# A change to a kernel

A Trainium2 kernel in raw Bass. Each change is traced through the code before it is run; then its result is given, and at the end why.

## The inputs

From the reference program:

~~~python
kernel_name = 'mk_lm_tower_d1_tok_ids1024_r4_60df3b'
~~~

The reference program's inputs, by name, type and shape:

~~~text
x: int32 [1, 2048]
L0_tok_emb_table: float32 [8000, 256]
L0_tok_Wq: float32 [6, 8, 32, 256]
L0_tok_Wk: float32 [6, 8, 32, 256]
L0_tok_Wv: float32 [6, 8, 32, 256]
L0_tok_Wo: float32 [6, 256, 256]
L0_tok_ff_w1: float32 [6, 1024, 256]
L0_tok_ff_b1: float32 [6, 1024]
L0_tok_ff_w2: float32 [6, 256, 1024]
L0_tok_ff_b2: float32 [6, 256]
L0_tok_ln1_w: float32 [6, 256]
L0_tok_ln1_b: float32 [6, 256]
L0_tok_ln2_w: float32 [6, 256]
L0_tok_ln2_b: float32 [6, 256]
L0_attn_Wq: float32 [256, 1024]
L0_attn_Wk: float32 [256, 1024]
L0_attn_Wv: float32 [256, 1024]
L0_attn_Wo: float32 [1024, 256]
L0_attn_bo: float32 [256]
L0_attn_P: float32 [64, 64]
L0_ffn_sg: float32 [704, 256]
L0_ffn_su: float32 [704, 256]
L0_ffn_sd: float32 [256, 704]
L0_ffn_rg: float32 [7, 704, 256]
L0_ffn_ru: float32 [7, 704, 256]
L0_ffn_rd: float32 [7, 256, 704]
L0_ffn_wr: float32 [7, 256]
L0_ffn_rb: float32 [7]
~~~

## The kernel

This version passes the check below. Parts that the changes do not touch are left out, as marked.

~~~python
from contextlib import ExitStack
import numpy as np
import concourse.bass as bass
from concourse import mybir
F32 = mybir.dt.float32
F32R = mybir.dt.float32r
I32 = mybir.dt.int32
U32 = mybir.dt.uint32
ALU = mybir.AluOpType
ACT = mybir.ActivationFunctionType
AX = mybir.AxisListType
RMAX = bass.bass_isa.ReduceOp.max
ds = bass.ds
P = 128
T = 2048
NT = T // P
D = 256
KD = D // P
NL = 6
F = 1024
FC = F // P
GT = 4
NG = NT // GT
GN = GT * P
V = 8000
H = 16
DH = 64
HD = H * DH
NP = H // 2
HALF = HD // 2
HH = H // 2
PW = P + 2
NE = 7
FI = 704
FIC = 6
FH = FI // 2
NR = 2 * T // P + NE
NU = NT + NR
ND = P
MU = T // P
EW = KD * FI * 2 + FIC * D
COLV = FC + 4 * KD
LN_EPS = 1e-5
EPS = 1e-4
DN = DH ** -0.25
LG = 4
def build(nc, d, out):
    ctx = ExitStack()
    with ctx:
        def sem(name):
            return ctx.enter_context(nc.semaphore(name))
        def allocator(stack):
            return lambda name, shape, dt=F32: stack.enter_context(nc.sbuf_tensor(name, shape, dt))
        def beneath(*specs):
            stack = ExitStack()
            made = [allocator(stack)(name, shape, F32R) for name, shape in specs]
            stack.close()
            return made if len(made) > 1 else made[0]
        bank = [ctx.enter_context(nc.psum_tensor(f"bank{i}", [P, 512], F32)) for i in range(8)]
        slots_x = nc.dram_tensor("slots_x", (NR * P, D), F32, kind="Internal").ap()
        slots_a = nc.dram_tensor("slots_a", (NR * P, 1), I32, kind="Internal").ap()
        y_tok = nc.dram_tensor("y_tok", (2 * T + ND, D), F32, kind="Internal").ap()
        sb = allocator(ctx)
# ... lines 64 to 75 left out
        sb = allocator(both)
# ... lines 77 to 113 left out
        def rows(n):
            at[0] += n
            return rows_mem[:, at[0] - n:at[0]]
# ... lines 117 to 126 left out
        sb = allocator(phase)
# ... lines 128 to 135 left out
        def low_part(name, shape):
            low = ExitStack()
            whole = allocator(low)(name + "r", shape)
            low.close()
            return whole, sb(name + "l", shape, F32R)
# ... lines 141 to 152 left out
        sb = allocator(phase)
        wpkh = beneath(("wpkh", [P, KD, HD]))
        kp = [sb(f"kp{i}", [P, HD]) for i in range(2)]
        vx = [sb("vx0", [P, NP, PW])]
        sb("gap", [P, 288])
        ddk = sb("ddk", [P, NT * HD])
        vx.append(sb("vx1", [P, NP, PW]))
        phase.close()
        phase = ExitStack()
        sb = allocator(phase)
        ctxs = sb("ctxs", [P, NP, P])
        kcol = sb("kcol", [P, NP])
        kcb = sb("kcb", [P, NP, P])
        ctxT = sb("ctxT", [P, NP, P])
        kcum = sb("kcum", [P, HD])
        cmat = sb("cmat", [P, NP, D])
        qsq = [sb(f"qsq{i}", [P, HALF]) for i in range(2)]
        qd = [sb(f"qd{i}", [P, HALF]) for i in range(2)]
        qe = [sb(f"qe{i}", [P, HALF]) for i in range(2)]
        ekc = sb("ekc", [P, 2 * HH])
        qp = [sb(f"qp{i}", [P, HALF]) for i in range(2)]
        qT = [sb(f"qT{i}", [P, 4, P]) for i in range(2)]
        qs = sb("qs", [P, 4, HH])
        qr = sb("qr", [P, 2, HH])
        phase.close()
        both.close()
        sb = allocator(ctx)
        wall = sb("wall", [P, NE * EW])
        lg = sb("lg", [P, NT, 8])
        pr = sb("pr", [P, NT, 8])
        rsm = sb("rsm", [P, 3, NT])
        top = sb("top", [P, NT, 8])
        idx = sb("idx", [P, NT, 8], U32)
        idxf = sb("idxf", [P, 2, NT])
        io8 = sb("io8", [P, MU])
        io8i = sb("io8i", [P, MU], I32)
        iou8 = sb("iou8", [P, MU])
        ioui = sb("ioui", [P, NR], I32)
# ... lines 191 to 232 left out
        z_done, s2_ok, ln2_step, std2 = sem("z_done"), sem("s2_ok"), sem("ln2_step"), sem("std2")
        hres_half, hres_ok = sem("hres_half"), sem("hres_ok")
        lnb_step, lnb_std, lnb_ok = sem("lnb_step"), sem("lnb_std"), sem("lnb_ok")
        wv_in, wo_in, wq_in, kc2_ok = sem("wv_in"), sem("wo_in"), sem("wq_in"), sem("kc2_ok")
        wkh_ok, wkl_ok, wvh_ok, wvl_ok = sem("wkh_ok"), sem("wkl_ok"), sem("wvh_ok"), sem("wvl_ok")
        wqh_ok, wql_ok, wpql_ok, qt_ok = sem("wqh_ok"), sem("wql_ok"), sem("wpql_ok"), sem("qt_ok")
        wp_done, wp_evac, wpkl_ok = sem("wp_done"), sem("wp_evac"), sem("wpkl_ok")
        ta2_done, ta2_evac, ta2_ok = sem("ta2_done"), sem("ta2_evac"), sem("ta2_ok")
        hnT_in = [sem(f"hnT_in{i}") for i in range(2)]
        k_done, kd_done, sq_ok, dg_ok, ddk_ok = sem("k_done"), sem("kd_done"), sem("sq_ok"), sem("dg_ok"), sem("ddk_ok")
        mx_step, mxa_ok, nmx_ok = sem("mx_step"), sem("mxa_ok"), sem("nmx_ok")
        z0_done, kset = sem("z0_done"), sem("kset")
        v_done, vx_ok, ke_ok, kp_ok, ctx_done = sem("v_done"), sem("vx_ok"), sem("ke_ok"), sem("kp_ok"), sem("ctx_done")
        ctxs_ok, ct_done, ct_ok, kc_done, kc_ok = sem("ctxs_ok"), sem("ct_done"), sem("ct_ok"), sem("kc_done"), sem("kc_ok")
        c_done, c_ok = sem("c_done"), sem("c_ok")
        q_done, qdd_done, qsq_ok, aq_step, qd_ok = sem("q_done"), sem("qdd_done"), sem("qsq_ok"), sem("aq_step"), sem("qd_ok")
        qe_ok, bq_step, qp_ok, tq_done, qT_ok = sem("qe_ok"), sem("bq_step"), sem("qp_ok"), sem("tq_done"), sem("qT_ok")
        o_done, h2_ok, bo_ok = sem("o_done"), sem("h2_ok"), sem("bo_ok")
        ln2p, ln2p_std, ln2p_ok = sem("ln2p"), sem("ln2p_std"), sem("ln2p_ok")
        rw_in, io_ok, rt_done, rT_ok, l_done = sem("rw_in"), sem("io_ok"), sem("rt_done"), sem("rT_ok"), sem("l_done")
        rt_step, pe_exp, hots_ok, cnt_done, slots_ok = sem("rt_step"), sem("pe_exp"), sem("hots_ok"), sem("cnt_done"), sem("slots_ok")
        zero_in, dump_in, scattered, ids_scattered = sem("zero_in"), sem("dump_in"), sem("scattered"), sem("ids_scattered")
        sa_in, sh_in, wall_in, pad_ok = sem("sa_in"), sem("sh_in"), sem("wall_in"), sem("pad_ok")
        xs_in = [sem(f"xs_in{i}") for i in range(2)]
        tu_done, xT1_ok, gu_done, sg_ok = sem("tu_done"), sem("xT1_ok"), sem("gu_done"), sem("sg_ok")
        h_ok, th_done, hhT_ok = sem("h_ok"), sem("th_done"), sem("hhT_ok")
        y_done, y_used = sem("y_done"), sem("y_used")
        y_out = [sem(f"y_out{i}") for i in range(2)]
        y_in = [sem(f"y_in{g}") for g in range(NT // LG)]
        f_step, yo_ok, o_out = sem("f_step"), sem("yo_ok"), sem("o_out")
        cbank = [6, 7, 3]
        cmat_bank = [6, 7, 4, 5]
        gub, thb, yb, xb, cb = [bank[0], bank[1], bank[4], bank[5]], [bank[2], bank[3]], bank[6], bank[7], bank[7]
        def token_bank(p):
            return bank[7 if p == 7 else p % 2]
        def normed_bank(i):
            return bank[(2 if i < 2 * (NG - 1) else 6) + i % 2]
        block = ctx.enter_context(nc.Block())
        def alone(eng):
            eng.sem_inc(waited, 1)
        @block.sync
        def _(sp):
# ... lines 275 to 301 left out
            def hnT_load(b, t):
                for part, whole in ((hnTh, hnh), (hnTl, hnl)):
                    sp.dma_start(part[b][:].rearrange("p a n -> p (a n)").bitcast(F32), whole[:, ds(t * D, D)].bitcast(F32))\
                        .then_inc(hnT_in[b], 16)
# ... lines 306 to 335 left out
            def xs_load(b, r):
                sp.dma_start(xs[b], slots_x[ds(r * P, P), :]).then_inc(xs_in[b], 16)
# ... lines 338 to 360 left out
        def _(pool):
# ... lines 362 to 374 left out
            pool.wait_ge(rows_in, 32)
            pool.tensor_tensor(ln1row[:, 1, :], ln1row[:, 1, :], ln1row[:, 2, :], ALU.add).then_inc(rows_ok, 1)
            pool.wait_ge(rows_ok, 1)
            def residual(l, n, b):
                pool.wait_ge(an_ok, n + 1)
                alone(pool)
                pool.tensor_tensor(ares[b][:], an[b][:],
                                   ln1row[:, 0, ds(l * D, D)].unsqueeze(1).to_broadcast([P, GT, D]), ALU.mult)\
                    .then_inc(ares_half, 1)
                pool.wait_ge(ares_half, n + 1)
                alone(pool)
                pool.tensor_tensor(ares[b][:], ares[b][:],
                                   ln1row[:, 1, ds(l * D, D)].unsqueeze(1).to_broadcast([P, GT, D]), ALU.add)\
                    .then_inc(ares_ok, 1)
# ... lines 389 to 391 left out
            def tower_output(g):
                hg = hres[:, g * GT * D:(g + 1) * GT * D].rearrange("p (t n) -> p t n", t=GT)
                pool.wait_ge(xn_ok, NL * NG + g + 1)
                pool.tensor_tensor(hg, xn[g][:], rowv[:, 0:1, :].to_broadcast([P, GT, D]), ALU.mult).then_inc(hres_half, 1)
                pool.wait_ge(hres_half, g + 1)
                pool.tensor_tensor(hg, hg, rowv[:, 1:2, :].to_broadcast([P, GT, D]), ALU.add).then_inc(hres_ok, 1)
            for u in range(NG):
                residual(NL - 1, (NL - 1) * NG + u, u % 2)
# ... lines 400 to 412 left out
            pool.tensor_tensor(hres[:].rearrange("p (t n) -> p t n", t=NT), hres[:].rearrange("p (t n) -> p t n", t=NT),
                               rowv[:, 2:3, :].to_broadcast([P, NT, D]), ALU.add).then_inc(bo_ok, 1)
            pool.wait_ge(wp_evac, 8)
            pool.tensor_tensor(wpql[:], wpq, wpqh[:], ALU.subtract).then_inc(wpql_ok, 1)
            pool.wait_ge(wvh_ok, 1)
            pool.tensor_tensor(wvl[:], wv[:], wvh[:], ALU.subtract).then_inc(wvl_ok, 1)
            pool.wait_ge(mx_step, 1)
            pool.partition_all_reduce(mxa[:], mx1[:], P, RMAX).then_inc(mxa_ok, 1)
            pool.wait_ge(wqh_ok, 1)
            pool.tensor_tensor(wql[:], wq[:], wqh[:], ALU.subtract).then_inc(wql_ok, 1)
            pool.wait_ge(kc_ok, 2)
            with pool.Fori(0, NT // 2) as i:
                for j in range(4):
                    pool.wait_ge(qe_ok, i * 4 + (j + 1))
                    pool.wait_ge(qp_ok, i * 4 + (j + 1))
                    pool.tensor_tensor(qt[j % 2], qe[j % 2][:], kcum[:, j % 2 * HALF:(j % 2 + 1) * HALF], ALU.mult)\
# ... lines 429 to 461 left out
        def _(pe):
            def mm_mix(l):
                pe.wait_ge(mix_in, l * 16 + 16)
                for ic in range(KD):
                    for jc in range(KD):
                        mm = pe.matmul(bank[2][:, ic * D:(ic + 1) * D], mixw[:, jc, ic * P:(ic + 1) * P],
                                       mixw[:, KD + jc, :], start=(jc == 0), stop=(jc == KD - 1))
                mm.then_inc(mm_done, 1)
            def turn_normed(i):
                pe.wait_ge(lnb_ok, i // 2 + 1)
                if i < 2:
                    pe.wait_ge(an_ok, NL * NG)
                elif i < 2 * (NG - 1):
                    pe.wait_ge(ta2_evac, i - 1)
                else:
                    pe.wait_ge(wp_evac, 8)
                for j in range(4):
                    t, c = 2 * i + j // 2, j % 2
                    mm = pe.transpose(normed_bank(i)[:, j * P:(j + 1) * P], hn[:, t * D + c * P:t * D + (c + 1) * P], ident[:])
                mm.then_inc(ta2_done, 1)
            def turn_x(n, g):
                pe.wait_ge(xn_ok, n + 1)
                for c in range(KD):
                    for t in range(GT):
                        mm = pe.transpose(bank[c][:, t * P:(t + 1) * P], xn[g][:, t, c * P:(c + 1) * P], ident[:])
                mm.then_inc(tx_done, 1)
            def turn_a(n, b):
                pe.wait_ge(an_ok, n + 1)
                for c in range(KD):
                    for t in range(GT):
                        mm = pe.transpose(bank[c][:, t * P:(t + 1) * P], an[b][:, t, c * P:(c + 1) * P], ident[:])
                mm.then_inc(ta_done, 1)
            def turn_z(n):
                pe.wait_ge(zt_ok, n * 2 + 2)
                for t in range(GT):
                    for c in range(KD):
                        at = t % 2 * D + c * P
                        mm = pe.transpose(bank[t // 2][:, at:at + P], zT[:, c, t * P:(t + 1) * P], ident[:])
                    if t % 2:
                        mm.then_inc(tz_done, 1)
            def mix(n):
                pe.wait_ge(xt_ok, n + 1)
                for t in range(GT):
                    for kc in range(KD):
                        mm = pe.matmul(bank[2 + t // 2][:, (t % 2) * D:(t % 2 + 1) * D], xT[:, kc, t * P:(t + 1) * P],
                                       mixT[:, kc, :], start=(kc == 0), stop=(kc == KD - 1))
                    if t % 2:
                        mm.then_inc(s_done, 1)
            def split_product(dst, parts, first, last):
                (wh, wl), (xh, xl) = parts
                pe.matmul(dst, wh, xh, start=first, stop=False)
                pe.matmul(dst, wh, xl, start=False, stop=False)
                return pe.matmul(dst, wl, xh, start=False, stop=last)
            def widen(l, n):
                pe.wait_ge(w1_ok, l + 1)
                pe.wait_ge(at_ok, n + 1)
                for c in range(FC):
                    if c >= 2:
                        pe.wait_ge(h_evac, n * FC + (c - 1))
                    for kc in range(KD):
                        cs = slice(c * P, (c + 1) * P)
                        mm = split_product(bank[4 + c % 2][:], ((w1h[:, kc, cs], w1l[:, kc, cs]), (aTh[:, kc, :], aTl[:, kc, :])),
                                           kc == 0, kc == KD - 1)
                    mm.then_inc(h_done, 1)
            def narrow(l, n, half):
                if half == 0:
                    pe.wait_ge(w2_ok, l + 1)
                for c in range(FC):
                    if half == 0:
                        pe.wait_ge(h_split, n * FC + (c + 1))
                    cs = slice(half * P, (half + 1) * P)
                    mm = split_product(bank[6 + half][:], ((w2h[:, c, cs], w2l[:, c, cs]), (hTh[:, c, :], hTl[:, c, :])),
                                       c == 0, c == FC - 1)
                mm.then_inc(z_done, 1)
# ... lines 536 to 600 left out
            def project(b, dst, w, hf, done):
                wh, wl = (x[:, :, hf * HALF:(hf + 1) * HALF] for x in w)
                for kc in range(KD):
                    mm = split_product(bank[dst][:], ((hnTh[b][:, kc, :], hnTl[b][:, kc, :]), (wh[:, kc, :], wl[:, kc, :])),
                                       kc == 0, kc == KD - 1)
                mm.then_inc(done, 1)
# ... lines 607 to 610 left out
            def key_pair(i):
                for b in range(2):
                    pe.wait_ge(hnT_in[b], i * 32 + 32)
                    for hf in range(2):
                        w = i * 4 + (2 * b + hf)
                        pe.wait_ge(sq_ok, w + 1)
                        project(b, 2 * hf, (wkh, wkl), hf, k_done)
                        pe.wait_ge(ddk_ok, w + 1)
                        project(b, 2 * hf + 1, (wpkh, wpkl), hf, kd_done)
# ... lines 620 to 622 left out
            with pe.Fori(1, NT // 2) as i:
                key_pair(i)
            pe.sem_inc(ctx_done, 2)
            pe.sem_inc(tq_done, 2)
            pe.wait_ge(ta2_evac, 2 * NG)
            pe.wait_ge(kset, 3)
# ... lines 629 to 638 left out
                        pe.wait_ge(vx_ok, i * 4 + (2 * b + hf + 1))
                        project(b, 4 + hf, (wvh, wvl), hf, v_done)
                for b in range(2):
                    pe.wait_ge(kp_ok, i * 2 + (b + 1))
                    pe.wait_ge(vx_ok, i * 4 + (2 * b + 4))
                    for p in range(NP):
                        mm = pe.matmul(bank[cbank[p // 3]][:, (p % 3) * PW:(p % 3 + 1) * PW], kp[b][:, p * P:(p + 1) * P],
                                       vx[b][:, p, :], start=False, stop=False, skip_group_check=True)
                    mm.then_inc(ctx_done, 1)
            def query(i, j):
                b, hf, w = j // 2 % 2, j % 2, i * 4 + j
                if hf == 0:
                    pe.wait_ge(hnT_in[b], i * 32 + 32 * (NT + 1 + j // 4))
                pe.wait_ge(qsq_ok, w + 1)
                project(b, 2 * hf, (wqh, wql), hf, q_done)
                pe.wait_ge(qd_ok, w + 1)
                project(b, 2 * hf + 1, (wpqh, wpql), hf, qdd_done)
            def turn_features(i, j):
                hf = j % 2
                pe.wait_ge(qp_ok, i * 4 + (j + 3))
                for p in range(4):
                    mm = pe.transpose(bank[4 + hf][:, p * P:(p + 1) * P], qp[hf][:, p * P:(p + 1) * P], ident[:])
                mm.then_inc(tq_done, 1)
            def attended(i, j):
                b, hf = j // 2 % 2, j % 2
                pe.wait_ge(qT_ok, i * 4 + (j + 1))
                if hf == 0:
                    pe.wait_ge(h2_ok, i * 2 + (j // 2 + 1))
                for p in range(4):
                    mm = pe.matmul(bank[6 + b][:, 0:D], qT[hf][:, p, :], cmat[:, hf * 4 + p, :],
                                   start=(hf == 0 and p == 0), stop=(hf == 1 and p == 3))
                if hf == 1:
                    mm.then_inc(o_done, 1)
# ... lines 672 to 706 left out
            def turn_r(p):
                pe.wait_ge(ln2p_ok, p + 2)
                if 2 <= p < 7:
                    pe.wait_ge(rT_ok, p - 1)
                for j in range(4):
                    at = (2 * p + j // 2) * D + j % 2 * P
                    mm = pe.transpose(token_bank(p)[:, j * P:(j + 1) * P], hn[:, at:at + P], ident[:])
                mm.then_inc(rt_done, 1)
            def columns(w, base, at, n):
                return w[:, ds(base + at, n)] if base is not None else w[:, at:at + n]
            def gate_up(i, j, half, w, base):
                if half == 0:
                    pe.wait_ge(xT1_ok, i * 2 + (j + 1))
                pe.wait_ge(h_ok, i * 4 + (2 * j + half + 1))
                for k in range(2):
                    for kc in range(KD):
                        mm = pe.matmul(gub[2 * half + k][:, 0:FH], xT1[j % 2][:, kc, :],
                                       columns(w, base, (k * KD + kc) * FI + half * FH, FH),
                                       start=(kc == 0), stop=(kc == KD - 1))
                mm.then_inc(gu_done, 1)
            def turn_h(i, j):
                pe.wait_ge(h_ok, i * 4 + (2 * j + 4))
                for c in range(FIC):
                    mm = pe.transpose(thb[c // 4][:, (c % 4) * P:(c % 4 + 1) * P], h[:, c * P:(c + 1) * P], ident[:])
                    if c in (3, FIC - 1):
                        mm.then_inc(th_done, 1)
            def down(i, j, w, base):
                pe.wait_ge(hhT_ok, i * 4 + (2 * j + 2))
                pe.wait_ge(y_used, i * 2 + (j + 1))
                for c in range(FIC):
                    mm = pe.matmul(yb[:, 0:D], hhT[:, c, :], columns(w, base, 2 * KD * FI + c * D, D),
                                   start=(c == 0), stop=(c == FIC - 1))
                mm.then_inc(y_done, 1)
            def turn_slots(i, j):
                pe.wait_ge(xs_in[j % 2], i * 16 + 16 * (j // 2 + 1))
                for kc in range(KD):
                    mm = pe.transpose(xb[:, kc * P:(kc + 1) * P], xs[j % 2][:, kc * P:(kc + 1) * P], ident[:])
                mm.then_inc(tu_done, 1)
            def expert(i, j):
                return pe.value_load(uei[0:1, ds(i * 2 + j, 1)], min_val=0, max_val=NE - 1) * EW
            last = NT // 2 - 1
            attended(last, 1)
            pe.wait_ge(qd_ok, 2 * NT - 1 + 2)
            for p in (0, 1):
                turn_r(p)
            turn_features(last, 2)
            for p in (2, 3):
                turn_r(p)
            attended(last, 2)
            turn_features(last, 3)
            for p in (4, 5, 6):
                turn_r(p)
            attended(last, 3)
            pe.wait_ge(sh_in, 16)
            pe.wait_ge(rT_ok, 7)
            gate_up(0, 0, 0, wsh, None)
            gate_up(0, 0, 1, wsh, None)
            turn_r(7)
            pe.wait_ge(qsq_ok, 2 * NT + 2)
            pe.wait_ge(qd_ok, 2 * NT + 2)
            pe.wait_ge(rw_in, 32)
            for t in range(NT):
                if t % 2 == 0:
                    pe.wait_ge(rT_ok, t // 2 + 1)
                for kc in range(KD):
                    mm = pe.matmul(bank[6][:, t * 8:(t + 1) * 8], rT[:, t * D + kc * P:t * D + (kc + 1) * P], wrT[:, kc, :],
                                   start=(kc == 0), stop=(kc == KD - 1))
            mm.then_inc(l_done, 1)
            pe.wait_ge(io_ok, 4)
            pe.wait_ge(pad_ok, 1)
            def shared(i, j):
                gate_up(i, j, 0, wsh, None)
                gate_up(i, j, 1, wsh, None)
                down(i, j - 1, wsh, None)
                turn_h(i, j)
# ... lines 782 to 800 left out
            HT = NT // 2
            pe.wait_ge(wall_in, 16 * NE)
            pe.wait_ge(slots_ok, 1)
            def routed(i, j, more=True):
                e = expert(i, j)
                gate_up(i + HT, j, 0, wall, e)
                if more:
                    turn_slots(i, j + 1)
                gate_up(i + HT, j, 1, wall, e)
                if isinstance(i, int) and 2 * i + j == 0:
                    down(HT, -1, wsh, None)
                else:
                    down(i + HT, j - 1, wall, expert(i, j - 1))
                turn_h(i + HT, j)
# ... lines 815 to 823 left out
        def _(act):
            def widened(l, n, chunks):
                for c in chunks:
                    act.wait_ge(h_done, n * FC + (c + 1))
                    alone(act)
                    act.activation(hTr[:, c, :], bank[4 + c % 2][:], ACT.Relu, bias=colv[:, ds(l * COLV + c, 1)])\
                        .then_inc(h_evac, 1)
                    act.wait_ge(h_evac, n * FC + (c + 1))
                    act.activation(hTh[:, c, :], hTr[:, c, :], ACT.Copy).then_inc(hh_ok, 1)
            def turned(done, n, dsts, l, at, ok):
                act.wait_ge(done, n + 1)
                alone(act)
                for dst in dsts:
                    for c in range(KD):
                        ins = act.activation(dst[:, c, :], bank[c][:], ACT.Identity,
                                             scale=colv[:, ds(l * COLV + (at + c), 1)],
                                             bias=colv[:, ds(l * COLV + (at + KD + c), 1)])
                ins.then_inc(ok, 1)
            def turned_x(l, u, n, ahead):
                turned(tx_done, n + ahead, (xT,), l if u + ahead < NG else l + 1, FC + 2 * KD, xt_ok)
            def turned_a(l, u, n, ahead):
                turned(ta_done, n + ahead, (aTh, aTr), l if u + ahead < NG else l + 1, FC, at_evac)
            def narrowed(n, half):
                act.wait_ge(z_done, n * 2 + (half + 1))
                act.activation(zT[:, half, :], bank[6 + half][:], ACT.Copy).then_inc(zt_ok, 1)
            def root(step, n, i, std):
                act.wait_ge(step, n * 3 + 2)
                act.activation(sd[i][:], mv[i][:, :, 1], ACT.Sqrt, bias=eps_t[:, 0:1]).then_inc(std, 1)
            def root_group(g):
                act.wait_ge(lnb_step, 3 * g + 2)
                act.activation(lnsd[:], lnm4[:].rearrange("p (t k) -> p t k", k=2)[:, :, 1], ACT.Sqrt,
                               bias=eps_t[:, 0:1]).then_inc(lnb_std, 1)
            def normed_turned(i):
                act.wait_ge(ta2_done, i + 1)
                act.wait_ge(hres_ok, i // 2 + 1)
                for dst in (hnh, hnT_all):
                    ins = act.activation(dst[:, i * 512:(i + 1) * 512], normed_bank(i)[:], ACT.Copy)
                ins.then_inc(ta2_evac, 1)
            def group(l, u, first, last):
                n = l * NG + u
# ... lines 864 to 905 left out
            for high_part, whole in ((wpkh, wpk), (wpqh, wpq)):
                for ic in range(KD):
                    for hf in range(2):
                        act.wait_ge(wp_done, i + 1)
                        for w in (high_part, whole):
                            ins = act.activation(w[:, ic, hf * HALF:(hf + 1) * HALF], bank[4 + i % 4][:], ACT.Copy, scale=DN)
                        ins.then_inc(wp_evac, 1)
                        i += 1
                if high_part is wpkh:
# ... lines 915 to 917 left out
            def key_squares(i):
                for j in range(4):
                    act.wait_ge(k_done, i * 4 + (j + 1))
                    act.wait_ge(dg_ok, i * 4 + (j + 1))
                    act.activation(sq[j % 2][:], bank[2 * (j % 2)][:], ACT.Square, scale=0.25).then_inc(sq_ok, 1)
            act.sem_inc(sq_ok, 2)
            key_squares(0)
            for i in (2 * NG - 2, 2 * NG - 1):
# ... lines 926 to 930 left out
            def q_square(i, j):
                act.wait_ge(q_done, i * 4 + (j + 1))
                act.activation(qsq[j % 2][:], bank[2 * (j % 2)][:], ACT.Square, scale=0.25).then_inc(qsq_ok, 1)
            act.wait_ge(kd_done, 2 * NT)
            act.wait_ge(wq_in, 16)
            act.activation(wqh[:], wq[:], ACT.Copy).then_inc(wqh_ok, 1)
            act.sem_inc(vx_ok, 2)
            act.wait_ge(nmx_ok, 1)
            act.wait_ge(kset, 3)
            with act.Fori(0, NT // 2) as i:
                for b in range(2):
                    act.wait_ge(ctx_done, i * 2 + (b + 1))
                    alone(act)
                    act.activation(kp[b][:], ddk[:, ds(i * (2 * HD) + b * HD, HD)], ACT.Exp, bias=nmx[:, 0:1])\
                        .then_inc(ke_ok, 1)
                    for hf in range(2):
                        act.wait_ge(v_done, i * 4 + (2 * b + hf + 1))
                        act.activation(vx[b][:, 4 * hf:4 * hf + 4, 0:P], bank[4 + hf][:].rearrange("p (a n) -> p a n", a=4),
                                       ACT.Copy).then_inc(vx_ok, 1)
            act.sem_inc(qsq_ok, 2)
            q_square(0, 0)
            act.wait_ge(ct_done, 1)
            for k in range(2):
                act.activation(ctxT[:, 4 * k:4 * k + 4, :].rearrange("p a n -> p (a n)"), bank[4 + k][:], ACT.Copy)\
                    .then_inc(ct_ok, 1)
            for k in range(4):
                act.wait_ge(c_done, k + 1)
                act.activation(cmat[:, 2 * k:2 * k + 2, :].rearrange("p a n -> p (a n)"), bank[cmat_bank[k]][:], ACT.Copy)\
                    .then_inc(c_ok, 1)
            def q_turned(i, j):
                act.wait_ge(tq_done, i * 4 + (j + 3))
                act.activation(qT[j % 2][:].rearrange("p a n -> p (a n)"), bank[4 + j % 2][:], ACT.Copy).then_inc(qT_ok, 1)
            def q_exp(i, j):
                act.wait_ge(qd_ok, i * 4 + (j + 3))
                act.wait_ge(qp_ok, i * 4 + (j + 1))
                act.activation(qe[j % 2][:], qd[j % 2][:], ACT.Exp).then_inc(qe_ok, 1)
            def pair_root(i):
                act.wait_ge(ln2p, i * 4 - 1)
                act.activation(lnsd[:, 0:2], lnm4[:, 0:4].rearrange("p (t k) -> p t k", k=2)[:, :, 1], ACT.Sqrt,
                               bias=eps_t[:, 0:1]).then_inc(ln2p_std, 1)
            for j in range(4):
                if j == 3:
                    q_turned(0, 0)
                if j > 0:
                    q_square(0, j)
                if j >= 1:
                    q_exp(0, j - 1)
            with act.Fori(1, NT // 2) as i:
                for j in range(4):
                    q_turned(i, j - 3)
                    if j == 3:
# ... lines 982 to 984 left out
            def tokens_turned(p):
                act.wait_ge(rt_done, p + 1)
                act.activation(rT[:, p * 2 * D:(p + 1) * 2 * D], token_bank(p)[:], ACT.Copy).then_inc(rT_ok, 1)
# ... lines 988 to 998 left out
            def gates(i, j, half):
                act.wait_ge(gu_done, i * 4 + (2 * j + half + 1))
                act.activation(sg[half][:], gub[2 * half][:, 0:FH], ACT.Silu).then_inc(sg_ok, 1)
            def h_turned(i, j):
                for k, n in enumerate((4, 2)):
                    act.wait_ge(th_done, i * 4 + (2 * j + k + 1))
                    act.activation(hhT[:, 4 * k:4 * k + n, :].rearrange("p c n -> p (c n)"), thb[k][:, 0:n * P], ACT.Copy)\
                        .then_inc(hhT_ok, 1)
            def tokens(i, j):
                act.wait_ge(gu_done, i * 4 + (2 * j - 2))
                alone(act)
                act.activation(xT1[j % 2][:].rearrange("p a n -> p (a n)"), rT[:, ds(i * (2 * D) + j * D, D)], ACT.Copy)\
                    .then_inc(xT1_ok, 1)
            def slots_turned(i, j):
                act.wait_ge(tu_done, i * 2 + (j + 1))
                act.activation(xT1[j % 2][:].rearrange("p a n -> p (a n)"), xb[:, 0:D], ACT.Copy).then_inc(xT1_ok, 1)
            def outputs(i, j, waits=True):
                act.wait_ge(y_done, i * 2 + (j + 1 + NT))
                if waits:
                    act.wait_ge(y_out[j % 2], i * 16 + 16 * (j // 2))
                act.activation(ys[j % 2][:], yb[:, 0:D], ACT.Copy).then_inc(y_used, 1)
            HT = NT // 2
# ... lines 1021 to 1026 left out
            act.wait_ge(rt_step, 3)
            act.activation(pr[:], pr[:], ACT.Exp).then_inc(pe_exp, 1)
            h_turned(0, 0)
            def shared(i, j):
                gates(i, j, 0)
                tokens(i, j + 1)
                gates(i, j, 1)
                h_turned(i, j)
# ... lines 1035 to 1041 left out
            def routed(i, j, more=True, y_too=True, y_waits=True):
                gates(i + HT, j, 0)
                if more:
                    slots_turned(i, j + 1)
                gates(i + HT, j, 1)
                if y_too:
                    outputs(i, j - 1, y_waits)
                h_turned(i + HT, j)
# ... lines 1050 to 1060 left out
        def _(dve):
            dve.wait_ge(ids_in, 16)
            dve.tensor_copy(idf[:], ids[:]).then_inc(ids_step, 1)
            dve.wait_ge(ids_step, 1)
            dve.tensor_scalar(neg[:], idf[:], 0.0, float(V), ALU.is_lt, ALU.mult).then_inc(ids_step, 1)
            dve.wait_ge(ids_step, 2)
            dve.tensor_tensor(idf[:], idf[:], neg[:], ALU.add).then_inc(ids_step, 1)
            dve.wait_ge(ids_step, 3)
            dve.tensor_scalar(idu[:], idf[:], 0.0, float(V - 1), ALU.max, ALU.min).then_inc(ids_step, 1)
            def embed(g):
                dve.wait_ge(gathered[g], 16 * GT)
                dve.sem_inc(xn_ok, 1)
            def mixed(l):
                dve.wait_ge(mm_done, l + 1)
                dve.tensor_tensor(mixT.rearrange("p a n -> p (a n)"), bank[2][:], eye2.rearrange("p a n -> p (a n)"),
                                  ALU.add).then_inc(mix_ok, 1)
            def statistics(n, i, src, step):
                for t in range(GT):
                    ins = dve.bn_stats(stat[i][:, t, :], src(t))
                ins.then_inc(step, 1)
                dve.wait_ge(step, n * 3 + 1)
                alone(dve)
                for t in range(GT):
                    ins = dve.bn_aggr(mv[i][:, t, :], stat[i][:, t, :])
                ins.then_inc(step, 1)
            def normalise(n, i, src, step, std, dst, ok):
                dve.wait_ge(std, n + 1)
                dve.reciprocal(rs[i][:], sd[i][:]).then_inc(step, 1)
                dve.wait_ge(step, n * 3 + 3)
                for t in range(GT):
                    ins = dve.tensor_scalar(dst[:, t, :], src(t), mv[i][:, t, 0:1], rs[i][:, t:t + 1], ALU.subtract, ALU.mult)
                ins.then_inc(ok, 1)
            def mixed_tile(t):
                return bank[2 + t // 2][:, (t % 2) * D:(t % 2 + 1) * D]
            def stats1(n, earlier=True):
                dve.wait_ge(s_done, n * 2 + 2)
                if earlier:
                    dve.wait_ge(an_ok, n)
                statistics(n, 0, mixed_tile, ln1_step)
            def norm1(n, b):
                normalise(n, 0, mixed_tile, ln1_step, std1, an[b], an_ok)
            def sum2(n, b):
                dve.wait_ge(xn_ok, n + NG)
                dve.wait_ge(ares_ok, n + 1)
                for half in range(2):
                    dve.wait_ge(tz_done, n * 2 + (half + 1))
                    dve.tensor_tensor(s2[:, 2 * half:2 * half + 2, :].rearrange("p a n -> p (a n)"), bank[half][:],
                                      ares[b][:, 2 * half:2 * half + 2, :].rearrange("p a n -> p (a n)"), ALU.add)\
                        .then_inc(s2_ok, 1)
            def norm2(n, g):
                dve.wait_ge(s2_ok, n * 2 + 2)
                statistics(n, 1, lambda t: s2[:, t, :], ln2_step)
                normalise(n, 1, lambda t: s2[:, t, :], ln2_step, std2, xn[g], xn_ok)
            def low(high_ok, value, whole, high_part, part, ok):
                dve.wait_ge(high_ok, value)
                dve.tensor_tensor(part, whole, high_part, ALU.subtract).then_inc(ok, 1)
            def split(w_in, l, whole, high_part, high_ok, part, ok):
                dve.wait_ge(w_in, l * 16 + 16)
                dve.tensor_copy(high_part[:], whole[:]).then_inc(high_ok, 1)
                low(high_ok, l + 1, whole[:], high_part[:], part[:], ok)
            def low_h(n, chunks):
                for c in chunks:
                    low(hh_ok, n * FC + (c + 1), hTr[:, c, :], hTh[:, c, :], hTl[:, c, :], h_split)
# ... lines 1124 to 1162 left out
            def norm_group(g):
# ... lines 1164 to 1166 left out
                for t in range(GT):
                    at = (g * GT + t) * D
                    ins = dve.bn_stats(lnst[:, t, :], hres[:, at:at + D])
                ins.then_inc(lnb_step, 1)
                dve.wait_ge(lnb_step, 3 * g + 1)
                for t in range(GT):
                    ins = dve.bn_aggr(lnm4[:, 2 * t:2 * t + 2], lnst[:, t, :])
                ins.then_inc(lnb_step, 1)
                dve.wait_ge(lnb_std, g + 1)
                dve.reciprocal(lnrs[:], lnsd[:]).then_inc(lnb_step, 1)
                dve.wait_ge(lnb_step, 3 * g + 3)
                for t in range(GT):
                    at = slice((g * GT + t) * D, (g * GT + t + 1) * D)
                    ins = dve.tensor_scalar(hn[:, at], hres[:, at], lnm4[:, 2 * t:2 * t + 1], lnrs[:, t:t + 1],
                                            ALU.subtract, ALU.mult)
                ins.then_inc(lnb_ok, 1)
            for u in range(NG):
                group(NL - 1, u, False, True)
                if u == 2:
                    norm_group(0)
            def low_normed(i):
                at = slice(i * 512, (i + 1) * 512)
                low(ta2_evac, i + 1, hnT_all[:, at], hnh[:, at], hnl[:, at], ta2_ok)
# ... lines 1190 to 1200 left out
            norm_group(NG - 1)
            def heads(ap):
                return ap.rearrange("p (h n) -> p h n", n=DH)
            def spread(ap):
                return ap.unsqueeze(2).to_broadcast([P, HH, DH])
            dve.sem_inc(dg_ok, 2)
            dve.sem_inc(ddk_ok, 2)
            def key_exponents(i):
                for j in range(4):
                    hf = j % 2
                    dve.wait_ge(kd_done, i * 4 + (j + 1))
                    dve.tensor_reduce(mxk[:, ds(i * 4 + j, 1)], bank[2 * hf + 1][:], AX.X, ALU.max)
                    dve.wait_ge(sq_ok, i * 4 + (j + 3))
                    dve.tensor_reduce(dg[hf][:], heads(sq[hf][:]), AX.X, ALU.add).then_inc(dg_ok, 1)
                    dve.wait_ge(dg_ok, i * 4 + (j + 3))
                    dve.tensor_tensor(heads(ddk[:, ds(i * (4 * HALF) + j * HALF, HALF)]), heads(bank[2 * hf + 1][:]),
                                      spread(dg[hf][:]), ALU.subtract).then_inc(ddk_ok, 1)
            key_exponents(0)
            for i in (2 * NG - 2, 2 * NG - 1):
                low_normed(i)
            with dve.Fori(1, NT // 2) as i:
                key_exponents(i)
            dve.wait_ge(ddk_ok, 2 * NT + 2)
            dve.tensor_reduce(mx1[:], mxk[:], AX.X, ALU.max).then_inc(mx_step, 1)
            dve.wait_ge(mxa_ok, 1)
            dve.tensor_scalar(nmx[:], mxa[:], -1.0, None, ALU.mult).then_inc(nmx_ok, 1)
            with dve.Fori(0, NT // 2) as i:
                for b in range(2):
                    dve.wait_ge(ke_ok, i * 2 + (b + 1))
                    dve.tensor_scalar(kp[b][:], kp[b][:], EPS, None, ALU.add).then_inc(kp_ok, 1)
            dve.sem_inc(qd_ok, 2)
            dve.wait_ge(ctx_done, NT + 2)
            dve.memset(ctxs[:], 0.0).then_inc(ctxs_ok, 1)
            dve.wait_ge(ctxs_ok, 1)
            for c, (bk, np_) in enumerate(zip(cbank, (3, 3, 2))):
                src = bank[bk][:, 0:np_ * PW].rearrange("p (a n) -> p a n", n=PW)
                for k in range(2):
                    r = slice(k * DH, (k + 1) * DH)
                    dve.tensor_copy(ctxs[r, 3 * c:3 * c + np_, r], src[r, :, r]).then_inc(ctxs_ok, 1)
                dve.tensor_copy(kcol[:, 3 * c:3 * c + np_], src[:, :, P]).then_inc(ctxs_ok, 1)
            dve.wait_ge(ctxs_ok, 10)
            for k in range(2):
                dve.tensor_copy(kcb[:, 4 * k:4 * k + 4, :], kcol[:, 4 * k:4 * k + 4].unsqueeze(2).to_broadcast([P, 4, P]))\
                    .then_inc(ctxs_ok, 1)
            dve.wait_ge(kc_done, 1)
            for k in range(2):
                dve.tensor_copy(kcum[:, k * HALF:(k + 1) * HALF], bank[2 + k][:]).then_inc(kc_ok, 1)
            dve.wait_ge(kc_ok, 2)
            dve.tensor_reduce(ekc[:], heads(kcum[:]), AX.X, ALU.add).then_inc(kc2_ok, 1)
            dve.wait_ge(kc2_ok, 1)
            dve.tensor_scalar(ekc[:], ekc[:], EPS, None, ALU.mult).then_inc(kc2_ok, 1)
            def exponents(i, j):
                hf = j % 2
                src = bank[2 * hf + 1]
                dve.wait_ge(qdd_done, i * 4 + (j + 1))
                dve.tensor_reduce(qs[:, 0, :], heads(src[:]), AX.X, ALU.max)
                dve.wait_ge(qsq_ok, i * 4 + (j + 3))
                dve.tensor_reduce(qs[:, 1, :], heads(qsq[hf][:]), AX.X, ALU.add).then_inc(aq_step, 1)
                dve.wait_ge(aq_step, i * 8 + (2 * j + 1))
                dve.tensor_tensor(qs[:, 2, :], qs[:, 0, :], qs[:, 1, :], ALU.add).then_inc(aq_step, 1)
                dve.wait_ge(aq_step, i * 8 + (2 * j + 2))
                dve.tensor_tensor(heads(qd[hf][:]), heads(src[:]), spread(qs[:, 2, :]), ALU.subtract).then_inc(qd_ok, 1)
            def features(i, j):
                hf = j % 2
                dve.wait_ge(qt_ok, i * 4 + (j + 1))
                dve.tensor_reduce(qr[:, 0, :], heads(qt[hf]), AX.X, ALU.add).then_inc(bq_step, 1)
                dve.wait_ge(bq_step, i * 12 + (3 * j + 1))
                dve.tensor_tensor(qr[:, 0, :], qr[:, 0, :], ekc[:, hf * HH:(hf + 1) * HH], ALU.add).then_inc(bq_step, 1)
                dve.wait_ge(bq_step, i * 12 + (3 * j + 2))
                dve.reciprocal(qr[:, 1, :], qr[:, 0, :]).then_inc(bq_step, 1)
                dve.wait_ge(bq_step, i * 12 + (3 * j + 3))
                dve.wait_ge(tq_done, i * 4 + (j + 1))
                dve.scalar_tensor_tensor(out=heads(qp[hf][:]), in0=heads(qe[hf][:]), scalar=EPS, in1=spread(qr[:, 1, :]),
                                         op0=ALU.add, op1=ALU.mult).then_inc(qp_ok, 1)
            def residual(i, b):
                dve.wait_ge(o_done, i * 2 + (b + 1))
                dve.tensor_tensor(hres[:, ds(i * (2 * D) + b * D, D)], bank[6 + b % 2][:, 0:D],
                                  hres[:, ds(i * (2 * D) + b * D, D)], ALU.add).then_inc(h2_ok, 1)
            def pair_stats(i, b):
                dve.wait_ge(h2_ok, i * 2 + (b + 1))
                alone(dve)
                dve.bn_stats(lnst[:, b, :], hres[:, ds(i * (2 * D) + (b - 2) * D, D)]).then_inc(ln2p, 1)
            def pair_aggr(i):
                dve.wait_ge(ln2p, i * 4 - 2)
                dve.wait_ge(ln2p_ok, i)
                alone(dve)
                for b in range(2):
                    ins = dve.bn_aggr(lnm4[:, 2 * b:2 * b + 2], lnst[:, b, :])
                ins.then_inc(ln2p, 1)
            def pair_apply(i):
                dve.wait_ge(ln2p_std, i)
                dve.reciprocal(lnrs[:, 0:2], lnsd[:, 0:2]).then_inc(ln2p, 1)
                dve.wait_ge(ln2p, i * 4)
                alone(dve)
                for b in range(2):
                    at = ds(i * (2 * D) + (b - 2) * D, D)
                    ins = dve.tensor_scalar(hn[:, at], hres[:, at], lnm4[:, 2 * b:2 * b + 1], lnrs[:, b:b + 1],
                                            ALU.subtract, ALU.mult)
                ins.then_inc(ln2p_ok, 1)
            dve.sem_inc(h_ok, 2)
            dve.sem_inc(ln2p_ok, 1)
            dve.sem_inc(qp_ok, 2)
            dve.sem_inc(h2_ok, 2)
            dve.wait_ge(bo_ok, 1)
# ... lines 1305 to 1330 left out
            def products(i, j):
                for half in range(2):
                    dve.wait_ge(sg_ok, i * 4 + (2 * j + half + 1))
                    dve.tensor_tensor(h[:, half * FH:(half + 1) * FH], gub[2 * half + 1][:, 0:FH], sg[half][:], ALU.mult)\
                        .then_inc(h_ok, 1)
            def shared_output(i, j):
                dve.wait_ge(y_done, i * 2 + (j + 1))
                dve.tensor_tensor(hres[:, ds(i * (2 * D) + j * D, D)], yb[:, 0:D], hres[:, ds(i * (2 * D) + j * D, D)], ALU.add)\
                    .then_inc(y_used, 1)
            count = [0]
            def step(ins):
                count[0] += 1
                ins.then_inc(rt_step, 1)
                dve.wait_ge(rt_step, count[0])
            def over_experts(ap):
                return ap.unsqueeze(2).to_broadcast([P, NT, 8])
# ... lines 1347 to 1377 left out
            for k in range(2):
                step(dve.tensor_tensor(hot[k][:], io8[:, 0:8].unsqueeze(1).to_broadcast([P, NT, 8]),
                                       over_experts(idxf[:, k, :]), ALU.is_equal))
            dve.tensor_tensor(hots[:], hot[0][:], hot[1][:], ALU.add).then_inc(hots_ok, 1)
            products(1, 1)
            shared_output(1, 0)
# ... lines 1384 to 1419 left out
            for t in range(NT):
                at = slice(t * D, (t + 1) * D)
                for k in range(2):
# ... lines 1423 to 1426 left out
                    dve.scalar_tensor_tensor(out=hres[:, at], in0=yl[k][:, at], scalar=wsc[:, k, t:t + 1],
                                             in1=hres[:, at], op0=ALU.mult, op1=ALU.add).then_inc([f_step, yo_ok][k], 1)
def kernel(**inputs):
    import concourse.bacc as bacc
    from concourse.bass_utils import run_bass_kernel_spmd
    a = {k: np.asarray(v) for k, v in inputs.items()}
    def chunks(w, n):
        lead = w.shape[:-2]
        return np.moveaxis(w.reshape(*lead, n, P, w.shape[-1]), -3, -2)
# ... lines 1436 to 1469 left out
    d = {k: nc.dram_tensor(f"in_{k}", v.shape, mybir.dt.from_np(v.dtype), kind="ExternalInput").ap()
         for k, v in arrays.items()}
    out = nc.dram_tensor("out", (T, D), F32, kind="ExternalOutput").ap()
# ... lines 1473 to 1476 left out
~~~

## The check

Each version is built for the chip and then run in the instruction-level simulator with its race detector on. The run must end, and the outputs must be finite and agree with the reference within bounds. A version can fail by a data race, a semaphore race, a deadlock, NaN or inf, wrong values, a read of memory that it has not written, or a refusal by the build. The simulator fills memory that was never written with NaN and refuses most reads of bytes that still belong to an earlier tile.

## Change 1, to the kernel above

~~~diff
--- before.py
+++ after.py
@@ -167,12 +167,12 @@
         kcum = sb("kcum", [P, HD])
         cmat = sb("cmat", [P, NP, D])
         qsq = [sb(f"qsq{i}", [P, HALF]) for i in range(2)]
-        qd = [sb(f"qd{i}", [P, HALF]) for i in range(2)]
         qe = [sb(f"qe{i}", [P, HALF]) for i in range(2)]
         ekc = sb("ekc", [P, 2 * HH])
         qp = [sb(f"qp{i}", [P, HALF]) for i in range(2)]
         qT = [sb(f"qT{i}", [P, 4, P]) for i in range(2)]
-        qs = sb("qs", [P, 4, HH])
+        qs = [sb(f"qs{i}", [P, 2, HH]) for i in range(2)]
+        qm = [sb(f"qm{i}", [P, HH]) for i in range(2)]
         qr = sb("qr", [P, 2, HH])
         phase.close()
         both.close()
@@ -245,7 +245,7 @@
         v_done, vx_ok, ke_ok, kp_ok, ctx_done = sem("v_done"), sem("vx_ok"), sem("ke_ok"), sem("kp_ok"), sem("ctx_done")
         ctxs_ok, ct_done, ct_ok, kc_done, kc_ok = sem("ctxs_ok"), sem("ct_done"), sem("ct_ok"), sem("kc_done"), sem("kc_ok")
         c_done, c_ok = sem("c_done"), sem("c_ok")
-        q_done, qdd_done, qsq_ok, aq_step, qd_ok = sem("q_done"), sem("qdd_done"), sem("qsq_ok"), sem("aq_step"), sem("qd_ok")
+        q_done, qdd_done, qsq_ok, aq_step, qm_ok = sem("q_done"), sem("qdd_done"), sem("qsq_ok"), sem("aq_step"), sem("qm_ok")
         qe_ok, bq_step, qp_ok, tq_done, qT_ok = sem("qe_ok"), sem("bq_step"), sem("qp_ok"), sem("tq_done"), sem("qT_ok")
         o_done, h2_ok, bo_ok = sem("o_done"), sem("h2_ok"), sem("bo_ok")
         ln2p, ln2p_std, ln2p_ok = sem("ln2p"), sem("ln2p_std"), sem("ln2p_ok")
@@ -651,7 +651,8 @@
                     pe.wait_ge(hnT_in[b], i * 32 + 32 * (NT + 1 + j // 4))
                 pe.wait_ge(qsq_ok, w + 1)
                 project(b, 2 * hf, (wqh, wql), hf, q_done)
-                pe.wait_ge(qd_ok, w + 1)
+                if not isinstance(i, int) or w >= 2:
+                    pe.wait_ge(qe_ok, w - 1)
                 project(b, 2 * hf + 1, (wpqh, wpql), hf, qdd_done)
             def turn_features(i, j):
                 hf = j % 2
@@ -746,7 +747,7 @@
                 return pe.value_load(uei[0:1, ds(i * 2 + j, 1)], min_val=0, max_val=NE - 1) * EW
             last = NT // 2 - 1
             attended(last, 1)
-            pe.wait_ge(qd_ok, 2 * NT - 1 + 2)
+            pe.wait_ge(qe_ok, 2 * NT - 1)
             for p in (0, 1):
                 turn_r(p)
             turn_features(last, 2)
@@ -763,7 +764,7 @@
             gate_up(0, 0, 1, wsh, None)
             turn_r(7)
             pe.wait_ge(qsq_ok, 2 * NT + 2)
-            pe.wait_ge(qd_ok, 2 * NT + 2)
+            pe.wait_ge(qe_ok, 2 * NT)
             pe.wait_ge(rw_in, 32)
             for t in range(NT):
                 if t % 2 == 0:
@@ -961,9 +962,12 @@
                 act.wait_ge(tq_done, i * 4 + (j + 3))
                 act.activation(qT[j % 2][:].rearrange("p a n -> p (a n)"), bank[4 + j % 2][:], ACT.Copy).then_inc(qT_ok, 1)
             def q_exp(i, j):
-                act.wait_ge(qd_ok, i * 4 + (j + 3))
+                act.wait_ge(qm_ok, i * 4 + (j + 1))
                 act.wait_ge(qp_ok, i * 4 + (j + 1))
-                act.activation(qe[j % 2][:], qd[j % 2][:], ACT.Exp).then_inc(qe_ok, 1)
+                for h1 in range(HH):
+                    hs = slice(h1 * DH, (h1 + 1) * DH)
+                    ins = act.activation(qe[j % 2][:, hs], bank[2 * (j % 2) + 1][:, hs], ACT.Exp, bias=qm[j % 2][:, h1:h1 + 1])
+                ins.then_inc(qe_ok, 1)
             def pair_root(i):
                 act.wait_ge(ln2p, i * 4 - 1)
                 act.activation(lnsd[:, 0:2], lnm4[:, 0:4].rearrange("p (t k) -> p t k", k=2)[:, :, 1], ACT.Sqrt,
@@ -1228,7 +1232,6 @@
                 for b in range(2):
                     dve.wait_ge(ke_ok, i * 2 + (b + 1))
                     dve.tensor_scalar(kp[b][:], kp[b][:], EPS, None, ALU.add).then_inc(kp_ok, 1)
-            dve.sem_inc(qd_ok, 2)
             dve.wait_ge(ctx_done, NT + 2)
             dve.memset(ctxs[:], 0.0).then_inc(ctxs_ok, 1)
             dve.wait_ge(ctxs_ok, 1)
@@ -1253,13 +1256,12 @@
                 hf = j % 2
                 src = bank[2 * hf + 1]
                 dve.wait_ge(qdd_done, i * 4 + (j + 1))
-                dve.tensor_reduce(qs[:, 0, :], heads(src[:]), AX.X, ALU.max)
+                dve.tensor_reduce(qs[hf][:, 0, :], heads(src[:]), AX.X, ALU.max)
                 dve.wait_ge(qsq_ok, i * 4 + (j + 3))
-                dve.tensor_reduce(qs[:, 1, :], heads(qsq[hf][:]), AX.X, ALU.add).then_inc(aq_step, 1)
-                dve.wait_ge(aq_step, i * 8 + (2 * j + 1))
-                dve.tensor_tensor(qs[:, 2, :], qs[:, 0, :], qs[:, 1, :], ALU.add).then_inc(aq_step, 1)
-                dve.wait_ge(aq_step, i * 8 + (2 * j + 2))
-                dve.tensor_tensor(heads(qd[hf][:]), heads(src[:]), spread(qs[:, 2, :]), ALU.subtract).then_inc(qd_ok, 1)
+                dve.tensor_reduce(qs[hf][:, 1, :], heads(qsq[hf][:]), AX.X, ALU.add).then_inc(aq_step, 1)
+                dve.wait_ge(aq_step, i * 4 + (j + 1))
+                dve.scalar_tensor_tensor(out=qm[hf][:], in0=qs[hf][:, 0, :], scalar=-1.0, in1=qs[hf][:, 1, :], op0=ALU.mult,
+                                         op1=ALU.subtract).then_inc(qm_ok, 1)
             def features(i, j):
                 hf = j % 2
                 dve.wait_ge(qt_ok, i * 4 + (j + 1))
~~~

### Trace

1. Hunks in order.
 - Allocation: `qd` (2 x 2048 B) goes. `qs` becomes two `[P, 2, HH]` tiles and `qm` two `[P, HH]` tiles. `qe`, `ekc`, `qp`, `qT` move down in SBUF.
 - Semaphores: `qd_ok` goes, `qm_ok` comes.
 - `query`: the wait before the second projection (banks 1, 3) becomes `qe_ok >= w - 1`, skipped for static w = 0, 1.
 - PE tail: two waits move from `qd_ok` to `qe_ok`, values 31 and 32.
 - `q_exp`: eight activations read bank 1 or 3 with bias `qm`.
 - DVE: the priming `sem_inc(qd_ok, 2)` goes; `exponents` writes `qm` in place of `qd`.

2. Arithmetic. The old result was exp(x - (max + diag)). The new bias is `in0 * -1.0 - in1` = -max - diag, and ACTIVATE computes func(scale*in + bias). For h1 = 0..7, `hs` covers 64 columns of the 512, and `qm[...][:, h1:h1+1]` is one value per partition. The layout of `heads` is "(h n)" with n = 64, so column h1 of the reduction belongs to that slice. Values agree.

3. Operand legality. ScalarE may read fp32 PSUM; the output and bias are SBUF fp32. The `scalar_tensor_tensor` has two SBUF inputs from partition 0, an immediate scalar and a `[P, 8]` output. Nothing illegal.

4. Does `qm` get written before its first read? `exponents(0,0)` increments `qm_ok` to 1 and `q_exp(0,0)` waits `i*4 + (j+1)` = 1. For w = 17 both sides use 18; for w = 31, 32. There is no priming and none is expected. `aq_step` now rises once per call: w = 0 waits 1, w = 5 (i=1, j=1) waits 6, w = 31 waits 32. The max reduction carries no increment, but the sum reduction follows it on the same queue. VectorE is a strict FIFO, and the combine comes after the second reduction's completion wait, with that op in between.

5. Can `project` overwrite bank 1 or 3 while ACT still reads it? For w, the previous user is w-2. `pe.wait_ge(qe_ok, w - 1)` needs exps 0..w-2, and only the eighth activation increments. ScalarE is a strict FIFO, so the other seven are before it. Exp w-2 itself waited `qm_ok >= w-1`, so DVE's max read of the bank is covered too. w = 2 waits 1, w = 4 waits 3, w = 31 waits 30. DVE and ACT never meet in one bank: ACT starts on w's bank after `qm_ok`, when DVE has finished with it.

6. The skipped waits, w = 0 and 1. Who last touched bank 1? The key phase: DVE's subtraction for w = 30. `query(0,0)` first waits `qsq_ok >= 1`, which ACT primes after its key loop, and that loop waited `nmx_ok`, behind `ddk_ok >= 2*NT + 2`. Ordered. For w = 1, bank 3 holds context and then the `kcum` sums, read by DVE until `kc_ok` 2. The removed wait was met at the priming of 2, placed before `dve.wait_ge(ctx_done, NT + 2)`, so it never ordered those reads. Their guard for banks 2 and 3 must lie in lines 672 to 706, left out; the removal takes no protection from it.

7. Reuse of `qm[hf]` and `qs[hf]`. DVE writes them for w+2 after `qdd_done >= w+3`, which PE issued after `qe_ok >= w+1`, so ACT's reads for w are done. `qsq[hf]` for w is rewritten by `q_square(w)`; in the printed prologue `q_exp(w-2)` precedes it on ACT, having waited `qm_ok >= w-1`, behind DVE's read of `qsq`. At j = 2, `q_exp(0,0)` stands before `q_square(0,2)`. `qe[hf]` keeps its guard `qp_ok >= w+1`, that is, features 0..w-2.

8. Does PE now wait on something behind itself? Query w needs exp w-2. In the printed ACT order that sits after `q_turned` of w-4 and `q_square` of w-1. The latter needs query w-1's first projection, already issued. Exp w-2 also needs features w-4, and those wait `tq_done` for the turn of w-6.
 - Prologue: query (0,2) waits `qe_ok` 1. `q_exp(0,0)` needs `q_done` 2, `qm_ok` 1 and `qp_ok` 1, primed to 2. It also stands behind ACT's `ct_done` and `c_done` waits, so the PE context products must precede query (0,2). ACT squares only w = 0 before them, which suggests this, but the PE lines are left out.
 - Steady state: the tail starts at `attended(last, 1)` and then `turn_features(last, 2)`, so turns trail queries by about two steps. The turn of w-4 is then before query w. Turning w-2 already required exp w-2, so the new wait mostly moves an existing dependence earlier.
 - `pair_root(i)` sits around lines 982 to 984. If it precedes square (i,3), DVE's aggregate must already come before `exponents(i,3)` completes. The exact PE and DVE loop bodies are unseen; no cycle shows in printed lines.

9. Tail. `qe_ok >= 31` comes before `turn_r(0)`, `turn_r(1)` in banks 0 and 1. Bank 1's last query use is w = 30, covered by exp 30; bank 0's square 30 is covered through `qm_ok`. `qe_ok >= 32` is already implied by `turn_features(last, 3)`, which needs features 31. Banks 2 and 3 serve `turn_h` after that. Does exp 30 need PE work after the wait? It needs features 28 and exponents 30, both earlier.

10. Moved addresses, from the phase start. In the previous phase, kp 0..8192, vx0 to 12352, gap to 13504, ddk 13504..79040, vx1 to 83200. Now ctxs through `cmat` end at 24608 unchanged and `qsq` ends at 28704. `qe` is 28704..32800, `ekc` to 32864, `qp` to 36960, `qT` to 41056, `qs` to 41184, `qm` to 41248, `qr` to 41312. Everything moved lies inside `ddk`, whose last reads are ACT's key exps. `qe` is ACT's own later write behind `qm_ok`. DVE's writes to `ekc`, `qp`, `qs` and `qm`, and ACT's to `qT`, come after `ctx_done` and `ke_ok`. `kp` and `vx` are not newly overlapped.

11. Later overlay: `wall` and the routing tiles are laid over `both` and this phase. The moved tiles may fall under another expert's 17408 B slice. The loads' waits (lines 306 to 335) and the size of `both` are left out, so this cannot be closed on the printed lines. The region shrinks at its top by about 4 KiB, and the tail waits still precede most routing writes.

12. Weighing. No printed line gives a fault. The riskiest new access is ACT's direct read of banks 1 and 3, closed by `pe.wait_ge(qe_ok, w - 1)`. The residue is a race from the moved tiles under an early `wall` load, then a deadlock through unseen PE order. The forecast is a pass.

Verdict before the run: it passes the check (chance of passing: 77 in 100).

### Result

The version passed the check.

## Why change 1 passed

A near version failed with a data race:

~~~text
RaceCondition: Single-core race (core 0)
WRITE(qs) without proper synchronization with prior op READ(qs) which is DVE instruction #1117, but this WRITE is only synchronized with DVE instructions through #1116.
Prior Instruction I-7293 : DVE TensorScalarPtr wait:S[aq_step]>=1 out=[dt.float32@qm0_set:[[8, 128], [1, 8]]] in=[dt.float32@qs_set:[[16, 128], [1, 8]], -1, dt.float32@qs_set+8:[[16, 128], [1, 8]]] op0=AluOpType.mult reverse0=False op1=AluOpType.subtract reverse1=False apply_transpose=False is_tensor_scalar_addr=False is_scalar_tensor_tensor=True is_tensor_tensor_scan=False negate_second_output=False  update:S[qm_ok]++1
[cut]
~~~

From that version to this one:

~~~diff
--- before.py
+++ after.py
@@ -172,5 +172,5 @@
         qp = [sb(f"qp{i}", [P, HALF]) for i in range(2)]
         qT = [sb(f"qT{i}", [P, 4, P]) for i in range(2)]
-        qs = sb("qs", [P, 2, HH])
+        qs = [sb(f"qs{i}", [P, 2, HH]) for i in range(2)]
         qm = [sb(f"qm{i}", [P, HH]) for i in range(2)]
         qr = sb("qr", [P, 2, HH])
@@ -1257,9 +1257,9 @@
                 src = bank[2 * hf + 1]
                 dve.wait_ge(qdd_done, i * 4 + (j + 1))
-                dve.tensor_reduce(qs[:, 0, :], heads(src[:]), AX.X, ALU.max)
+                dve.tensor_reduce(qs[hf][:, 0, :], heads(src[:]), AX.X, ALU.max)
                 dve.wait_ge(qsq_ok, i * 4 + (j + 3))
-                dve.tensor_reduce(qs[:, 1, :], heads(qsq[hf][:]), AX.X, ALU.add).then_inc(aq_step, 1)
+                dve.tensor_reduce(qs[hf][:, 1, :], heads(qsq[hf][:]), AX.X, ALU.add).then_inc(aq_step, 1)
                 dve.wait_ge(aq_step, i * 4 + (j + 1))
-                dve.scalar_tensor_tensor(out=qm[hf][:], in0=qs[:, 0, :], scalar=-1.0, in1=qs[:, 1, :], op0=ALU.mult,
+                dve.scalar_tensor_tensor(out=qm[hf][:], in0=qs[hf][:, 0, :], scalar=-1.0, in1=qs[hf][:, 1, :], op0=ALU.mult,
                                          op1=ALU.subtract).then_inc(qm_ok, 1)
             def features(i, j):
~~~

The weakest place is the reuse of the small statistics tile `qs` on the Vector engine. `exponents` ends with a combine that reads `qs[hf]` and increments only `qm_ok`, and no DVE line waits on `qm_ok`. The next call waits only on `qdd_done` before its max reduction, which writes a `qs` half.

In the near version `qs` was one tile. The message names the reader: the combine with `wait:S[aq_step]>=1` and output `qm0`, hence w = 0, instruction #1117. The unordered write is likely the max reduction of w = 1. Its `qdd_done` wait of 2 brings nothing about that combine, because PE's `qe_ok` wait for w covers only exps 0..w-2, which is none for w = 1. DVE is known complete only through #1116, likely the sum reduction.

With `qs[hf]`, the next writer of the same half is w + 2. It waits `qdd_done` >= w + 3; PE issued that projection after `qe_ok` >= w + 1; exp w had waited `qm_ok` >= w + 1. So the read is finished.

The old kernel also had one `qs`, but its wait on `aq_step` for `2 * j + 2` completed the add before the subtraction, and the subtraction read only `qs[:, 2, :]`. The deciding rule comes from the message: DVE queue order alone does not order this write after the read.

On a chip. No chip run of this version is shown, and a pass in the simulator leaves that open.

The trace in hindsight. The forecast was right. Step 7 decided it: it takes `qs[hf]` and `qm[hf]` through `qdd_done` >= w+3, `qe_ok` >= w+1 and the exponentials, which is the chain that the near version's single tile lacks for w + 1. Step 12 ranked the direct reads of banks 1 and 3 as riskiest instead, though the near run failed at `qs`.

The recounted counts and addresses hold, such as `qr` ending at 41312.

Steps 6, 8 and 11 rested on left-out lines: the guard of banks 2 and 3, the PE and DVE loop order, and the `wall` loads. The pass settles these in the simulator: no deadlock through PE order and no race reported for the moved tiles.

To carry over. When a step that waited for its own engine's result is fused into the last reader of a scratch tile, check what orders the next call's first write after that read; if only another engine's round trip does, count how many calls later it arrives and whether the tile has that many copies.
